# A change to a kernel

A Trainium2 kernel in raw Bass. Each change is traced through the code before it is run; then its result is given, and at the end why.

## The inputs

From the reference program:

~~~python
kernel_name = 'mk_gps_d1_gnn_r8_fb7c90'
~~~

The reference program's inputs, by name, type and shape:

~~~text
x: float32 [12500, 256]
src: int32 [200000]
dst: int32 [200000]
edge_type_16: int32 [200000]
L0_gnn_relvectors: float32 [16, 256]
L0_gnn_w_ih: float32 [768, 256]
L0_gnn_w_hh: float32 [768, 256]
L0_gnn_b_ih: float32 [768]
L0_gnn_b_hh: float32 [768]
L0_mix_Wq: float32 [256, 256]
L0_mix_bq: float32 [256]
L0_mix_Wk: float32 [256, 256]
L0_mix_bk: float32 [256]
L0_mix_Wv: float32 [256, 256]
L0_mix_bv: float32 [256]
L0_mix_Wo: float32 [256, 256]
L0_mix_bo: float32 [256]
L0_mix_W1: float32 [256, 1024]
L0_mix_b1: float32 [1024]
L0_mix_W2: float32 [1024, 256]
L0_mix_b2: float32 [256]
L0_mix_ln1_g: float32 [256]
L0_mix_ln1_b: float32 [256]
L0_mix_ln2_g: float32 [256]
L0_mix_ln2_b: float32 [256]
L0_ffn_Wr: float32 [256, 8]
L0_ffn_br: float32 [8]
L0_ffn_W1: float32 [8, 256, 256]
L0_ffn_b1: float32 [8, 256]
L0_ffn_g1: float32 [8, 256]
L0_ffn_be1: float32 [8, 256]
L0_ffn_m1: float32 [8, 256]
L0_ffn_v1: float32 [8, 256]
L0_ffn_W2: float32 [8, 256, 256]
L0_ffn_b2: float32 [8, 256]
L0_ffn_g2: float32 [8, 256]
L0_ffn_be2: float32 [8, 256]
L0_ffn_m2: float32 [8, 256]
L0_ffn_v2: float32 [8, 256]
L0_ffn_Wo: float32 [8, 256, 256]
L0_ffn_bo: float32 [8, 256]
~~~

## The kernel

This version passes the check below. Parts that the changes do not touch are left out, as marked.

~~~python
from contextlib import ExitStack
import concourse.bass as bass
from concourse import mybir
ALU = mybir.AluOpType
ACT = mybir.ActivationFunctionType
AX = mybir.AxisListType
F32 = mybir.dt.float32
F32R = mybir.dt.float32r
F16 = mybir.dt.float16
I32 = mybir.dt.int32
P = 128
N, D = 12500, 256
KT = D // P
TPG = 4
G = TPG * P
GROUPS = -(-N // G)
PAIRS = GROUPS // 2
NP = GROUPS * G
# ... lines 19 to 22 left out
SA, SB = 2, 14
SUPER = GROUPS * (SA + SB)
EP = SUPER * SC * P
RELS = 16
# ... lines 27 to 32 stand in the diff
DEN_EPS = 1e-6
PAIR = 2048.0
RT = N // P + 1
RW = D + RELS
MW = 2 * D + RELS
VALID = N - (GROUPS - 1) * G
# ... lines 39 to 44 stand in the diff
    if not isinstance(value, int) or value > 0:
        eng.wait_ge(sem, value)
# ... lines 47 to 53 left out
def rsqrt(dve, y, v, t, done, base):
    dve.wait_ge(done, base)
    dve.tensor_scalar(y.bitcast(I32), v.bitcast(I32), -0.5, 1597463007.0,
                      ALU.mult, ALU.add).then_inc(done, 1)
    k = base + 1
    for _ in range(NEWTON):
        dve.wait_ge(done, k)
        dve.scalar_tensor_tensor(t, y, -0.5, y, ALU.mult, ALU.mult).then_inc(done, 1)
        dve.wait_ge(done, k + 1)
        dve.tensor_tensor(t, t, v, ALU.mult).then_inc(done, 1)
# ... lines 64 to 73 stand in the diff
    dve.wait_ge(done, base + 1)
    dve.sem_inc(done, 1)
    for j in range(TPG):
        ins = dve.bn_aggr(w["mv"][:, j, :], w["st"][:, j, :])
    ins.then_inc(done, 1)
# ... lines 79 to 94 stand in the diff
    return ap.unsqueeze(1).broadcast_to([ap.shape[0], n, ap.shape[1]])
# ... lines 96 to 98 left out
    def sb(self, name, shape, dt):
        return self.ctx.enter_context(self.nc.sbuf_tensor(f"{self.phase}_{name}", shape, dt))
    def ps(self, name, shape):
        return self.ctx.enter_context(self.nc.psum_tensor(f"{self.phase}_ps_{name}", shape, F32))
    def sem(self, name):
        return self.ctx.enter_context(self.nc.semaphore(f"{self.phase}_{name}"))
def norm_phase(nc, a, d, keep):
    with ExitStack() as ctx:
        m = Names(nc, ctx, "norm")
        x = [m.sb(f"x{u}", [P, TPG, D], F32) for u in range(2)]
        xn = [m.sb(f"xn{u}", [P, TPG, D], F32) for u in range(2)]
        pair = [m.sb(f"pair{u}", [P, TPG, 2, D], F16) for u in range(2)]
        xT = [m.sb(f"xT{u}", [P, KT, G], F32) for u in range(2)]
# ... lines 112 to 114 left out
        ends_all = m.sb("ends_all", [P, 2, SUPER], F32)
        psT = [m.ps(f"T{u}", [P, KT, G]) for u in range(2)]
        x_in = [m.sem(f"x_in{u}") for u in range(2)]
# ... lines 118 to 128 left out
        with nc.Block() as block:
# ... lines 130 to 157 left out
            def _(dve):
# ... lines 159 to 173 left out
                def low_half(g, u):
                    dve.wait_ge(high_done, g + 1)
                    dve.scalar_tensor_tensor(pair[u][:, :, 0, :], xn[u][:, :, :], PAIR,
                                             pair[u][:, :, 1, :], ALU.mult, ALU.subtract
# ... lines 178 to 194 stand in the diff
            def _(pool):
                pool.memset(keep["red"][:, :, :], 0.0)
                pool.wait_ge(ends_done, 1)
                pool.partition_all_reduce(ends_all[:, :, :].rearrange("p a s -> p (a s)"),
                                          ends[:, :, :].rearrange("p a s -> p (a s)"), P,
                                          bass.bass_isa.ReduceOp.max).then_inc(reduced, 1)
# ... lines 201 to 230 left out
def super_a(i, u, q):
# ... lines 232 to 240 stand in the diff
        wkv = m.sb("wkv", [P, KT, 2 * D], F32)
        wq = m.sb("wq", [P, KT, D], F32)
        wo = m.sb("wo", [P, KT, D], F32)
# ... lines 244 to 257 stand in the diff
        hot = m.sb("hot", [P, 2, SC, P], F16)
        xT = [m.sb(f"xT{u}", [P, KT, G], F32) for u in range(2)]
        xn = m.sb("xn", [P, TPG, D], F32)
        ex = m.sb("ex", [P, G], F32)
        qphi = m.sb("qphi", [P, KT, G], F32)
        x1T = m.sb("x1T", [P, KT, G], F32)
        h = m.sb("h", [P, FT, G], F32)
# ... lines 265 to 278 stand in the diff
        pbf = pb[:, :, :].rearrange("p (b j) d -> p b (j d)", b=2)
# ... lines 280 to 285 stand in the diff
        edge_b_in = [m.sem(f"edge_b_in{u}") for u in range(2)]
# ... lines 287 to 289 left out
        summed = m.sem("summed")
# ... lines 291 to 308 stand in the diff
                def edges_a(g, u):
                    sp.dma_start(edge_a[u][:, :, :, :], a["edges_a"][g]).then_inc(edge_a_in[u], 16)
                def edges_b(g, u):
                    sp.dma_start(edge_b[u][:, :, :, :], a["edges_b"][g]).then_inc(edge_b_in[u], 16)
                edges_a(0, 0)
                edges_b(0, 0)
                sp.dma_start(xT[0][:, :, :], d["xnT"][0]).then_inc(xT_in[0], 16)
# ... lines 316 to 327 left out
                sp.dma_start(xT[1][:, :, :], d["xnT"][1]).then_inc(xT_in[1], 16)
                def group_b(g, u, i, more):
                    if more:
                        wait(sp, super_done, 0 if isinstance(g, int) and g == 0
                             else g * SB + GROUPS * SA)
                        edges_b(g + 1, 1 - u)
                        sp.wait_ge(att, ATT * (g + 1))
                        sp.wait_ge(x1_mm, g + 1)
                        sp.dma_start(xn[:, :, :], rows(d["xn"], g + 1)).then_inc(xn_in, 16)
# ... lines 337 to 348 stand in the diff
                sp.dma_start(rows(d["mid"], GROUPS - 1), out[0]).then_inc(stored, 16)
                sp.wait_ge(stored, 16 * GROUPS)
            @block.gpsimd
            def _(pool):
                def gather(c, edge, edge_in):
                    pool.wait_ge(edge_in[c.u], 16 * (c.i + 1))
# ... lines 355 to 370 left out
            def _(pe):
                visit = pe.alloc_register("pe_visit")
# ... lines 373 to 379 stand in the diff
                        pe.wait_ge(hot_ready, v + 1)
                        pe.wait_ge(added, v + 1)
                        to = seg[:, bass.ds(v % 2, 1), :].rearrange("p a d -> p (a d)")
                        on = hot[:, bass.ds(v % 2, 1), :, :].rearrange("p a c n -> p (a c) n")
                        for k in range(SC):
                            pe.matmul(to[:, 0:RW], on[:, k, :], msg[c.ring][:, k, D:MW],
                                      start=(k == 0), stop=False)
                            ins = pe.matmul(to[:, 0:D], on[:, k, :], msg[c.ring][:, k, 0:D],
                                            start=False, stop=(k == SC - 1))
                        ins.then_inc(summed, 1)
                        pe.reg_add(visit, visit, 1)
                    pe.drain().then_inc(super_done, 1)
# ... lines 392 to 395 left out
                def group_a(g, u, i, more):
# ... lines 397 to 403 left out
                    def accumulate(j):
# ... lines 405 to 409 left out
                        for b in range(KT):
                            ins = pe.matmul(acc[:, b, 0:P + 1], kphi[j % 2][0:n, b * P:(b + 1) * P],
                                            va[j % 2][0:n, b, 0:P + 1], start=False, stop=last,
                                            skip_group_check=True)
# ... lines 414 to 425 left out
                def query(g, b):
                    if b == 0:
                        pe.wait_ge(xT_in[1], 16 * (PAIRS + 1 + g))
                        wait(pe, q_act, KT * g)
                        wait(pe, h_done, FT * (g - 1))
                    for k in range(KT):
# ... lines 432 to 456 stand in the diff
                                               keep["ident"][:, :])
                    ins.then_inc(x1_mm, 1)
                def feed(g, f, more):
                    if f == 0:
                        pe.wait_ge(x1T_done, KT * (g + 1))
                    if f == 2:
                        if more:
                            pe.wait_ge(q_act, KT * (g + 2))
                        else:
                            pe.wait_ge(h_done, FT * g)
                    if f >= 4:
                        pe.wait_ge(h_done, FT * g + f - 3)
                    for k in range(KT):
                        ins = pe.matmul(ring[f % 4], w1[:, k, f * P:(f + 1) * P], x1T[:, k, :],
                                        start=(k == 0), stop=(k == KT - 1))
                    ins.then_inc(ff1_mm, 1)
                def feed_back(g, j, more):
# ... lines 474 to 480 stand in the diff
                                        start=(k == 0), stop=(k == FT - 1))
                    if j == TPG - 1:
                        ins.then_inc(ff2_mm, 1)
# ... lines 484 to 491 stand in the diff
                    segment(super_b(i, u, 0))
# ... lines 493 to 500 left out
                    segment(super_b(i, u, 3))
                    feed(g, 2, more)
# ... lines 503 to 515 stand in the diff
                    segment(super_b(i, u, 8))
# ... lines 517 to 524 left out
            def _(act):
                feats = "(k p) n -> p k n"
                for t, src in ((wkv[:, :, :], a["w_kv"].rearrange(feats, p=P)),
                               (bkv[:, :], a["b_kv"].partition_broadcast(P)),
                               (keep["iota"][:, :], a["iota"].partition_broadcast(P)),
                               (keep["base"][:, :], a["tile_base"].partition_broadcast(P)),
                               (wq[:, :, :], a["w_q"].rearrange(feats, p=P)),
# ... lines 532 to 539 stand in the diff
                act.wait_ge(set_up, 1)
# ... lines 541 to 547 left out
                def query_act(g):
                    wait(act, wo_mm, g)
                    for b in range(KT):
                        act.wait_ge(q_mm, KT * g + b + 1)
                        wait(act, qphi_done, KT * g + b)
# ... lines 553 to 566 stand in the diff
                    for k in range(KT):
                        act.activation(x1T[:, k, :], pbf[:, k, :], ACT.Identity, scale=g1[:, k:k + 1],
                                       bias=n1b[:, k:k + 1]).then_inc(x1T_done, 1)
                    if more:
# ... lines 571 to 595 stand in the diff
                for r in range(2):
                    ins = dve.memset(va[r][:, :, P:P + 2], 1.0)
                ins.then_inc(set_up, 1)
                dve.wait_ge(w_in, N_W)
                dve.wait_ge(set_up, 1)
                dve.tensor_tensor(row_res, row_n1b, row_b2, ALU.add).then_inc(set_up, 1)
                def add_last(v):
                    t = dve.snap(last, min_val=0, max_val=RT - 1)
                    dve.wait_ge(summed, v + 1)
                    dve.wait_ge(added, v + 1)
# ... lines 606 to 624 stand in the diff
                            hot[:, bass.ds(v % 2, 1), :, :].rearrange("p a c n -> p (a c) n"),
                            e[:, 1, :].unsqueeze(2).broadcast_to([P, SC, P]),
                            keep["base"][:, bass.ds(t, 1)], across(keep["iota"][:, :], SC),
                            ALU.subtract, ALU.is_equal).then_inc(hot_ready, 1)
                        add_last(v)
# ... lines 630 to 635 stand in the diff
                        wait(dve, kv_act, TPG * g + j - 1)
                        wait(dve, acc_mm, TPG * g + j - 1)
                        dve.tensor_tensor(kb[j % 2], pa[j % 2][:, 0:D], bkv[:, 0:D], ALU.add)
                        dve.tensor_tensor(va[j % 2][:, :, 0:P],
                                          pa[j % 2][:, D:2 * D].rearrange("p (b c) -> p b c", b=KT),
                                          bkv[:, D:2 * D].rearrange("p (b c) -> p b c", b=KT),
                                          ALU.add).then_inc(kv_bias, 1)
                    def phi(j):
# ... lines 644 to 649 stand in the diff
                    phi(0)
# ... lines 651 to 657 left out
                dve.wait_ge(acc_mm, TPG * (GROUPS - 1) + -(-VALID // P))
# ... lines 659 to 677 stand in the diff
                                      ).then_inc(xn_bo, 1)
                def result_in(g, u):
# ... lines 680 to 731 stand in the diff
                        query_phi(g + 1, 0)
                        query_phi(g + 1, 1)
                    edges(3)
                    if more:
# ... lines 736 to 769 stand in the diff
        m = Names(nc, ctx, "gru")
# ... lines 771 to 776 left out
        xT = [m.sb(f"xT{u}", [P, KT, G], F32) for u in range(2)]
# ... lines 778 to 781 left out
        relT = m.sb("relT", [RELS, G], F32)
# ... lines 783 to 788 stand in the diff
        p_relT = p_out[0:RELS, 0:2, :].rearrange("p a d -> p (a d)")
        w_in = [m.sem(f"w_in{s}") for s in range(2)]
        c_in = m.sem("c_in")
        w_split = m.sem("w_split")
        w_high = m.sem("w_high")
# ... lines 794 to 799 stand in the diff
             "copied", "relT_mm", "relT_done", "red_mm", "high", "x_low", "r_high", "r_low", "gates",
             "reset", "hn", "pre", "tan", "diff", "prod", "g_done", "out_mm", "sum_done"))
        feats = "(k p) n -> p k n"
        with nc.Block() as block:
            @block.sync
            def _(sp):
                sp.dma_start(raw[:, :, :], a["w_ihT"].rearrange(feats, p=P)).then_inc(w_in[0], 16)
# ... lines 807 to 814 stand in the diff
                    if more:
                        wait(sp, g_done, KT * g)
                        sp.dma_start(xT[1 - u][:, :, :], d["xnT"][g + 1]).then_inc(xT_in[1 - u], 16)
# ... lines 818 to 823 stand in the diff
                for u in range(2):
# ... lines 825 to 831 stand in the diff
# ... lines 832 to 881 left out
            def _(act):
# ... lines 883 to 901 left out
                def group(g, u, i, more):
# ... lines 903 to 905 left out
                    for b in range(KT):
# ... lines 907 to 913 left out
                        act.activation(gz[:, :], p_gate[1][:, :], ACT.Sigmoid,
                                       bias=gate_b[:, KT + b:KT + b + 1]).then_inc(reset, 1)
# ... lines 916 to 920 left out
# ... lines 921 to 927 stand in the diff
                    dve.wait_ge(w_high, s + 1)
                    dve.tensor_tensor(w_lo[s][:, :, :], raw[:, :, :], w_hi[s][:, :, :].bitcast(F32),
                                      ALU.subtract).then_inc(w_split, 1)
                def group(g, u, i, more):
                    dve.wait_ge(high, g + 1)
                    wait(dve, gates, 4 * KT * g)
                    for b in range(KT):
                        dve.tensor_tensor(x_lo[:, b, :], xT[u][:, b, :], x_hi[:, b, :].bitcast(F32),
                                          ALU.subtract).then_inc(x_low, 1)
# ... lines 937 to 940 left out
                    for b in range(KT):
# ... lines 942 to 945 left out
                        dve.scalar_tensor_tensor(gn[:, :], p_gate[3][:, :], col[:, 3 * KT + b:3 * KT + b + 1],
                                                 gr[:, :], ALU.add, ALU.mult).then_inc(hn, 1)
                        dve.wait_ge(hn, item + 1)
                        dve.tensor_tensor(gn[:, :], p_gate[2][:, :], gn[:, :], ALU.add).then_inc(pre, 1)
# ... lines 950 to 955 left out
# ... lines 956 to 963 stand in the diff
def experts_phase(nc, a, d, keep):
    with ExitStack() as ctx:
# ... lines 966 to 973 left out
        bo = m.sb("bo", [NE, D], F32)
        bn = m.sb("bn", [P, 5, 2, NE * KT], F32)
        scale, shift = m.sb("scale", [P, 2, NE * KT], F32), m.sb("shift", [P, 2, NE * KT], F32)
# ... lines 977 to 995 left out
        c_in = m.sem("c_in")
        w_high, w_low, prep = m.sem("w_high"), m.sem("w_low"), m.sem("prep")
        x_in = [m.sem(f"x_in{u}") for u in range(2)]
# ... lines 999 to 1007 left out
        SOFTMAX = 5
# ... lines 1009 to 1286 left out
def build(nc, a):
    d = {"xn": nc.dram_tensor("xn_rows", (NP, D), F32).ap(),
         "xnT": nc.dram_tensor("xn_turned", (GROUPS + 1, P, KT, G), F32).ap(),
         "pairs": nc.dram_tensor("xn_pairs", (NP, 2 * D), F16).ap(),
         "mid": nc.dram_tensor("mid_rows", (NP, D), F32).ap(),
         "all": nc.dram_tensor("all_rows", (NP, D), F32).ap()}
    with ExitStack() as ctx:
        keep = {}
        m = Names(nc, ctx, "keep")
        keep["ident"] = m.sb("ident", [P, P], F32)
        with ExitStack() as sums:
# ... lines 1298 to 1305 stand in the diff
            gru_phase(nc, a, d, keep)
        experts_phase(nc, a, d, keep)
def kernel(x, src, dst, edge_type_16, **w):
# ... lines 1309 to 1311 left out
    def get(name):
        return np.asarray(w[name])
# ... lines 1314 to 1318 left out
    edges = np.zeros((3, EP), np.int32)
# ... lines 1320 to 1323 left out
    M, F, R = "L0_mix_", "L0_ffn_", "L0_gnn_"
    b_ih, b_hh = get(R + "b_ih"), get(R + "b_hh")
    arrays = {
# ... lines 1327 to 1331 left out
        "iota": np.arange(P, dtype=np.float32),
        "tile_base": np.arange(TILES, dtype=np.float32) * P,
# ... lines 1334 to 1341 stand in the diff
        "rel": get(R + "relvectors"),
        "gru_cols": np.concatenate([columns(b_ih), columns(b_hh[2 * D:])], axis=1),
# ... lines 1344 to 1358 left out
~~~

## The check

Each version is built for the chip and then run in the instruction-level simulator with its race detector on. The run must end, and the outputs must be finite and agree with the reference within bounds. A version can fail by a data race, a semaphore race, a deadlock, NaN or inf, wrong values, a read of memory that it has not written, or a refusal by the build. The simulator fills memory that was never written with NaN and refuses most reads of bytes that still belong to an earlier tile.

## Change 1, to the kernel above

~~~diff
--- before.py
+++ after.py
@@ -27,6 +27,7 @@
 FF = 1024
 FT = FF // P
 HD = 32
+HPT = P // HD
 NE = 8
 LN_EPS = 1e-5
 BN_EPS = 1e-3
@@ -39,6 +40,7 @@
 NEWTON = 3
 RSQRT_OPS = 1 + 3 * NEWTON
 NORM_OPS = 4 + RSQRT_OPS + 1
+STAT_OPS = 4 + RSQRT_OPS + 1
 assert GROUPS % 2 == 1 and EP >= E and TILES <= P
 assert 2 * SA % RING == 0 and 2 * SB % RING == 0 and SB == 10 + TPG
 def wait(eng, sem, value):
@@ -64,10 +66,19 @@
         dve.wait_ge(done, k + 2)
         dve.scalar_tensor_tensor(y, t, 1.5, y, ALU.add, ALU.mult).then_inc(done, 1)
         k = k + 3
+def norm_stats(dve, x, w, done, base):
+    norm_scale(dve, x, w, done, base)
+    dve.wait_ge(done, base + STAT_OPS - 1)
+    dve.scalar_tensor_tensor(w["nb"][:, :], w["mv"][:, :, 0], -1.0, w["rs"][:, :],
+                             ALU.mult, ALU.mult).then_inc(done, 1)
 def norm_rows(dve, out, x, w, done, base):
-    norm_rows_a(dve, x, w, done, base)
-    norm_rows_b(dve, out, x, w, done, base)
-def norm_rows_a(dve, x, w, done, base):
+    norm_scale(dve, x, w, done, base)
+    dve.wait_ge(done, base + 4 + RSQRT_OPS)
+    for j in range(TPG):
+        ins = dve.tensor_scalar(out[:, j, :], x[:, j, :], w["mv"][:, j, 0:1], w["rs"][:, j:j + 1],
+                                ALU.subtract, ALU.mult)
+    ins.then_inc(done, 1)
+def norm_scale(dve, x, w, done, base):
     for j in range(TPG):
         ins = dve.bn_stats(w["st"][:, j, :], x[:, j, :])
     ins.then_inc(done, 1)
@@ -79,16 +90,10 @@
     dve.wait_ge(done, base + 3)
     dve.tensor_scalar(w["ve"][:, :], w["mv"][:, :, 1], LN_EPS, None, ALU.add).then_inc(done, 1)
     rsqrt(dve, w["rs"][:, :], w["ve"][:, :], w["tt"][:, :], done, base + 4)
-def norm_rows_b(dve, out, x, w, done, base):
-    dve.wait_ge(done, base + 4 + RSQRT_OPS)
-    for j in range(TPG):
-        ins = dve.tensor_scalar(out[:, j, :], x[:, j, :], w["mv"][:, j, 0:1], w["rs"][:, j:j + 1],
-                                ALU.subtract, ALU.mult)
-    ins.then_inc(done, 1)
 def norm_work(sb, name=""):
     return {"st": sb(name + "stats", [P, TPG, 6], F32), "mv": sb(name + "mean_var", [P, TPG, 2], F32),
             "ve": sb(name + "var_eps", [P, TPG], F32), "rs": sb(name + "rstd", [P, TPG], F32),
-            "tt": sb(name + "newton", [P, TPG], F32)}
+            "tt": sb(name + "newton", [P, TPG], F32), "nb": sb(name + "mean_rstd", [P, TPG], F32)}
 def rows(ap, g):
     return ap.rearrange("(g j p) d -> g p j d", j=TPG, p=P)[g]
 def across(ap, n):
@@ -178,17 +183,17 @@
                                              ).then_inc(low_done, 1)
                 each_group(dve, group)
                 dve.wait_ge(reduced, 1)
-                dve.tensor_copy(keep["count"][:, :], ends_all[:, 0, :])
-                dve.tensor_scalar(keep["first"][:, :], ends_all[:, 1, :], -1.0, None, ALU.mult
+                dve.tensor_copy(keep["reach"][:, :, 1], ends_all[:, 0, :])
+                dve.tensor_scalar(keep["reach"][:, :, 0], ends_all[:, 1, :], -1.0, None, ALU.mult
                                   ).then_inc(ends_done, 1)
                 dve.wait_ge(ends_done, 2)
-                dve.tensor_scalar(keep["count"][:, :], keep["count"][:, :], 7, None,
+                dve.tensor_scalar(keep["reach"][:, :, 1], keep["reach"][:, :, 1], 7, None,
                                   ALU.logical_shift_right)
-                dve.tensor_scalar(keep["first"][:, :], keep["first"][:, :], 7, None,
+                dve.tensor_scalar(keep["reach"][:, :, 0], keep["reach"][:, :, 0], 7, None,
                                   ALU.logical_shift_right).then_inc(ends_done, 1)
                 dve.wait_ge(ends_done, 3)
-                dve.scalar_tensor_tensor(keep["count"][:, :], keep["count"][:, :], 1.0,
-                                         keep["first"][:, :], ALU.add, ALU.subtract
+                dve.scalar_tensor_tensor(keep["reach"][:, :, 1], keep["reach"][:, :, 1], 1.0,
+                                         keep["reach"][:, :, 0], ALU.add, ALU.subtract
                                          ).then_inc(ends_done, 1)
                 dve.wait_ge(ends_done, 4)
             @block.gpsimd
@@ -232,9 +237,8 @@
     return Super(0, 2 * SA, i, SA * u + q, u, q)
 def super_b(i, u, q):
     return Super(GROUPS * SA, 2 * SB, i, SB * u + q, u, q)
-ATT = 1 + NORM_OPS + 2
-ATT_N = 1 + NORM_OPS
-END = 1 + NORM_OPS + 3
+ATT = 1 + STAT_OPS + 2
+END = 1 + STAT_OPS + 1
 def mix_phase(nc, a, d, keep):
     with ExitStack() as ctx:
         m = Names(nc, ctx, "mix")
@@ -244,14 +248,14 @@
         w1 = m.sb("w1", [P, KT, FF], F32)
         w2 = m.sb("w2", [P, FT, D], F32)
         bkv = m.sb("bkv", [P, 2 * D], F32)
-        row6 = m.sb("row6", [P, 6, D], F32)
-        row_bo, row_n1b, row_b2, row_g2, row_n2b, row_g1 = (row6[:, c, :] for c in range(6))
+        row5 = m.sb("row5", [P, 5, D], F32)
+        row_bo, row_n1b, row_b2, row_g2, row_g1 = (row5[:, c, :] for c in range(5))
         row_res = row_n1b
         col = m.sb("col", [P, 3 * KT + FT], F32)
         bq, g1, n1b, b1 = (col[:, 0:KT], col[:, KT:2 * KT], col[:, 2 * KT:3 * KT], col[:, 3 * KT:])
         kvb = m.sb("kvb", [P, KT, P], F32)
-        ksb = m.sb("ksb", [P, KT, P], F32)
-        eps = m.sb("eps", [P, 1], F32)
+        ksb = m.sb("ksb", [P, KT, HPT], F32)
+        rec = m.sb("rec", [P, TPG, KT, HPT], F32)
         edge_a = [m.sb(f"edge_a{u}", [P, SA, 3, SC], I32) for u in range(2)]
         edge_b = [m.sb(f"edge_b{u}", [P, SB, 3, SC], I32) for u in range(2)]
         msg = [m.sb(f"msg{r}", [P, SC, MW], F16) for r in range(RING)]
@@ -265,14 +269,14 @@
         out0 = m.sb("out", [P, TPG, D], F32)
         w, w2nd = norm_work(m.sb), norm_work(m.sb, "2nd_")
         out = [out0[:, :, :], wkv[:, :, :].rearrange("p k (a d) -> p (k a) d", a=2)]
-        z = bkv[:, :]
-        x = xT[0][:, :, :].rearrange("p k (a d) -> p (k a) d", a=2)
+        aT = [bkv[:, :], ex[:, :]]
+        attn = qphi[:, :, :].rearrange("p k (a d) -> p (k a) d", a=2)
         kb = [h[:, r, 0:D] for r in (0, 1)]
         va = [h[:, 2 + r, 0:KT * (P + 2)].rearrange("p (b c) -> p b c", b=KT) for r in (0, 1)]
         kex = [h[:, 4 + r, 0:D] for r in (0, 1)]
         kre = [h[:, 4 + r, D:2 * D] for r in (0, 1)]
         kphi = [h[:, 6 + r, 0:D] for r in (0, 1)]
-        zero, ones = qphi[:, 0, 0:P], x1T[:, 0, 0:HD]
+        zero = qphi[:, 0, 0:P]
         pa = [m.ps(f"pa{r}", [P, G]) for r in range(2)]
         pb = m.ps("pb", [P, TPG, D])
         pc = m.ps("pc", [P, TPG, D])
@@ -280,6 +284,7 @@
         pcf = pc[:, :, :].rearrange("p (b j) d -> p b (j d)", b=2)
         ring = [pbf[:, 0, :], pbf[:, 1, :], pa[0][:, :], pa[1][:, :]]
         seg = m.ps("seg", [P, 2, 2 * D])
+        den = seg[:, 0, RW:RW + TPG * KT * HPT].rearrange("p (j b h) -> p j b h", j=TPG, b=KT)
         acc = pcf[:, 0, 0:KT * (P + 2)].rearrange("p (b c) -> p b c", b=KT)
         w_in = m.sem("w_in")
         edge_a_in = [m.sem(f"edge_a_in{u}") for u in range(2)]
@@ -291,18 +296,19 @@
         added = m.sem("added")
         super_done = m.sem("super_done")
         xT_in = [m.sem(f"xT_in{u}") for u in range(2)]
-        xn_in, x_in = m.sem("xn_in"), m.sem("x_in")
+        xn_in = m.sem("xn_in")
         set_up = m.sem("set_up")
         kv_mm, kv_bias, kv_act, kphi_done, acc_mm = (
             m.sem(n) for n in ("kv_mm", "kv_bias", "kv_act", "kphi_done", "acc_mm"))
         heads_done = m.sem("heads_done")
-        q_mm, q_act, qphi_done, nd_mm, den_done, rec_done, attn_done, wo_mm = (
-            m.sem(n) for n in ("q_mm", "q_act", "qphi_done", "nd_mm", "den_done", "rec_done",
-                               "attn_done", "wo_mm"))
+        q_mm, q_act, qphi_done, nd_mm, rec_done, attn_done, turn_mm, aT_done, wo_mm = (
+            m.sem(n) for n in ("q_mm", "q_act", "qphi_done", "nd_mm", "rec_done", "attn_done",
+                               "turn_mm", "aT_done", "wo_mm"))
+        att_norm, end_norm = m.sem("att_norm"), m.sem("end_norm")
         xn_bo, att, x1_mm, x1T_done, ff1_mm, h_done, ff2_mm, end, stored = (
             m.sem(n) for n in ("xn_bo", "att", "x1_mm", "x1T_done", "ff1_mm", "h_done", "ff2_mm",
                                "end", "stored"))
-        N_W = 16 * 11
+        N_W = 16 * 10
         with nc.Block() as block:
             @block.sync
             def _(sp):
@@ -337,12 +343,9 @@
                     if not (isinstance(g, int) and g >= GROUPS - 2):
                         sp.wait_ge(q_mm, KT * (g + 2))
                         sp.dma_start(xT[1][:, :, :], d["xnT"][g + 2]).then_inc(xT_in[1], 16)
-                    if isinstance(g, int) and g == 0:
-                        sp.dma_start(x, rows(a["x"], 0)).then_inc(x_in, 16)
-                    else:
+                    if not (isinstance(g, int) and g == 0):
                         sp.wait_ge(end, END * g)
                         sp.dma_start(rows(d["mid"], g - 1), out[1 - u]).then_inc(stored, 16)
-                        sp.dma_start(x, rows(a["x"], g)).then_inc(x_in, 16)
                 each_group(sp, group_b)
                 sp.wait_ge(xT_in[1], 16 * (PAIRS + GROUPS + 1))
                 sp.wait_ge(end, END * GROUPS)
@@ -373,7 +376,8 @@
                 pe.reg_mov(visit, 0)
                 pe.sem_inc(summed, 1)
                 def segment(c):
-                    count = pe.value_load(keep["count"][0:1, bass.ds(c.s, 1)], min_val=1, max_val=RT)
+                    count = pe.value_load(keep["reach"][0:1, bass.ds(c.s, 1), 1], min_val=1,
+                                          max_val=RT)
                     with pe.Fori(0, count):
                         v = pe.snap(visit)
                         pe.wait_ge(gathered[c.ring], 16 * SC * (c.turn + 1))
@@ -432,25 +436,35 @@
                         ins = pe.matmul(pa[b][:, :], wq[:, k, b * P:(b + 1) * P], xT[1][:, k, :],
                                         start=(k == 0), stop=(k == KT - 1))
                     ins.then_inc(q_mm, 1)
-                def attend(g, b):
-                    pe.wait_ge(qphi_done, KT * g + b + 1)
-                    wait(pe, attn_done, KT * g + b)
-                    if b == 0:
-                        wait(pe, end, END * (g - 2) + 1)
-                    pe.matmul(pcf[:, 0, :], kvb[:, b, :], qphi[:, b, :], start=True, stop=True)
-                    pe.matmul(pcf[:, 1, :], ksb[:, b, :], qphi[:, b, :], start=True, stop=True
-                              ).then_inc(nd_mm, 1)
+                def attend(g):
+                    pe.wait_ge(qphi_done, KT * (g + 1))
+                    wait(pe, end, END * (g - 2) + 1)
+                    for j in range(TPG):
+                        for b in range(KT):
+                            q = qphi[:, b, j * P:(j + 1) * P]
+                            pe.matmul(pc[:, j, b * P:(b + 1) * P], q, kvb[:, b, :], start=True,
+                                      stop=True, skip_group_check=True)
+                            ins = pe.matmul(den[:, j, b, :], q, ksb[:, b, :], start=True, stop=True,
+                                            skip_group_check=True)
+                    ins.then_inc(nd_mm, 1)
+                def turn_attention(g):
+                    pe.wait_ge(attn_done, g + 1)
+                    for k in range(KT):
+                        for j in range(TPG):
+                            ins = pe.transpose(pcf[:, k, j * P:(j + 1) * P],
+                                               attn[:, j, k * P:(k + 1) * P], keep["ident"][:, :])
+                    ins.then_inc(turn_mm, 1)
                 def project_out(g):
-                    pe.wait_ge(attn_done, KT * (g + 1))
+                    pe.wait_ge(aT_done, KT * (g + 1))
                     if not (isinstance(g, int) and g == 0):
                         pe.wait_ge(h_done, FT * (g - 1) + FT - 2)
                     for j in range(TPG):
                         for k in range(KT):
-                            ins = pe.matmul(pb[:, j, :], qphi[:, k, j * P:(j + 1) * P], wo[:, k, :],
+                            ins = pe.matmul(pb[:, j, :], aT[k][:, j * P:(j + 1) * P], wo[:, k, :],
                                             start=(k == 0), stop=(k == KT - 1))
                     ins.then_inc(wo_mm, 1)
                 def turn(g):
-                    pe.wait_ge(att, ATT * g + ATT_N)
+                    pe.wait_ge(att_norm, g + 1)
                     for k in range(KT):
                         for j in range(TPG):
                             ins = pe.transpose(pbf[:, k, j * P:(j + 1) * P], xn[:, j, k * P:(k + 1) * P],
@@ -474,7 +488,7 @@
                     if j == 0:
                         pe.wait_ge(h_done, FT * (g + 1))
                         if more:
-                            pe.wait_ge(attn_done, KT * (g + 2))
+                            pe.wait_ge(aT_done, KT * (g + 2))
                         wait(pe, end, END * (g - 1) + 1)
                     for k in range(FT):
                         ins = pe.matmul(pc[:, j, :], h[:, k, j * P:(j + 1) * P], w2[:, k, :],
@@ -484,8 +498,8 @@
                 pe.wait_ge(heads_done, 1)
                 query(0, 0)
                 query(0, 1)
-                attend(0, 0)
-                attend(0, 1)
+                attend(0)
+                turn_attention(0)
                 project_out(0)
                 def group_b(g, u, i, more):
                     turn(g)
@@ -503,13 +517,13 @@
                     feed(g, 3, more)
                     segment(super_b(i, u, 4))
                     if more:
-                        attend(g + 1, 0)
+                        attend(g + 1)
+                    segment(super_b(i, u, 5))
                     feed(g, 4, more)
-                    segment(super_b(i, u, 5))
                     feed(g, 5, more)
-                    if more:
-                        attend(g + 1, 1)
                     segment(super_b(i, u, 6))
+                    if more:
+                        turn_attention(g + 1)
                     feed(g, 6, more)
                     segment(super_b(i, u, 7))
                     feed(g, 7, more)
@@ -532,8 +546,7 @@
                                (wo[:, :, :], a["w_o"].rearrange(feats, p=P)),
                                (w1[:, :, :], a["w_ff1"].rearrange(feats, p=P)),
                                (w2[:, :, :], a["w_ff2"].rearrange(feats, p=P)),
-                               (row6[:, 0:5, :], a["rows5"].partition_broadcast(P)),
-                               (row_g1, a["ln1_g"].partition_broadcast(P)),
+                               (row5[:, :, :], a["mix_rows"].partition_broadcast(P)),
                                (col[:, :], a["mix_cols"])):
                     act.dma_start(t, src).then_inc(w_in, 16)
                 act.wait_ge(w_in, N_W)
@@ -553,14 +566,20 @@
                         act.activation(ex[:, :], pa[b][:, :], ACT.Exp, bias=bq[:, b:b + 1])
                         act.activation(qphi[:, b, :], pa[b][:, :], ACT.Relu, bias=bq[:, b:b + 1]
                                        ).then_inc(q_act, 1)
-                def denominator(g, b):
-                    k = KT * g + b
-                    act.wait_ge(nd_mm, k + 1)
-                    wait(act, attn_done, k)
-                    act.activation(z, pcf[:, 1, :], ACT.Identity, bias=eps[:, :]).then_inc(den_done, 1)
+                def turn_out(g):
+                    act.wait_ge(turn_mm, g + 1)
+                    wait(act, wo_mm, g)
+                    for k in range(KT):
+                        act.activation(aT[k], pcf[:, k, :], ACT.Copy).then_inc(aT_done, 1)
+                def apply_norm(rowsets, wk, chain, value, done):
+                    act.wait_ge(chain, value)
+                    for j in range(TPG):
+                        ins = act.activation(rowsets[:, j, :], rowsets[:, j, :], ACT.Identity,
+                                             scale=wk["rs"][:, j:j + 1], bias=wk["nb"][:, j:j + 1])
+                    ins.then_inc(done, 1)
                 query_act(0)
-                denominator(0, 0)
-                denominator(0, 1)
+                turn_out(0)
+                apply_norm(xn, w, att, 1 + STAT_OPS, att_norm)
                 def group_b(g, u, i, more):
                     act.wait_ge(x1_mm, g + 1)
                     wait(act, ff1_mm, FT * g)
@@ -571,25 +590,28 @@
                         query_act(g + 1)
                     wait(act, ff2_mm, g)
                     for f in range(FT):
-                        if f == 4 and more:
-                            denominator(g + 1, 0)
-                        if f == 6 and more:
-                            denominator(g + 1, 1)
+                        if f == 6:
+                            if more:
+                                turn_out(g + 1)
                         act.wait_ge(ff1_mm, FT * g + f + 1)
                         act.activation(h[:, f, :], ring[f % 4], ACT.Relu, bias=b1[:, f:f + 1]
                                        ).then_inc(h_done, 1)
+                        if f == 5 and not (isinstance(g, int) and g == 0):
+                            apply_norm(out[1 - u], w2nd, end, END * (g - 1) + 1 + STAT_OPS, end_norm)
+                    if more:
+                        apply_norm(xn, w, att, ATT * (g + 1) + 1 + STAT_OPS, att_norm)
                 each_group(act, group_b)
+                apply_norm(out[0], w2nd, end, END * (GROUPS - 1) + 1 + STAT_OPS, end_norm)
             @block.vector
             def _(dve):
                 visit = dve.alloc_register("dve_visit")
                 tile = dve.alloc_register("dve_tile")
+                count = dve.alloc_register("dve_count")
                 last = dve.alloc_register("dve_last")
                 dve.reg_mov(visit, 0)
                 dve.reg_mov(last, 0)
                 dve.sem_inc(added, 1)
                 dve.memset(zero, 0.0)
-                dve.memset(ones, 1.0)
-                dve.memset(eps[:, :], DEN_EPS)
                 dve.memset(kvb[:, :, :], 0.0)
                 dve.memset(ksb[:, :, :], 0.0)
                 dve.memset(seg[:, 1, 0:RW], 0.0)
@@ -606,19 +628,18 @@
                     red = keep["red"][:, bass.ds(t, 1), :].rearrange("p a d -> p (a d)")
                     was = seg[:, bass.ds((v + 1) % 2, 1), 0:RW].rearrange("p a d -> p (a d)")
                     dve.tensor_tensor(red, was, red, ALU.add).then_inc(added, 1)
-                def segment(c, edge, edge_in):
-                    first = dve.value_load(keep["first"][0:1, bass.ds(c.s, 1)], min_val=0,
-                                           max_val=RT - 1)
-                    count = dve.value_load(keep["count"][0:1, bass.ds(c.s, 1)], min_val=1,
-                                           max_val=RT)
-                    dve.reg_mov(tile, first)
+                def load_reach(s):
+                    dve.load([tile, count], keep["reach"][0:1, bass.ds(s, 1), :]
+                             .rearrange("p a d -> p (a d)"))
+                def segment(c, edge, edge_in, last_one=False):
+                    visits = dve.snap(count, min_val=1, max_val=RT)
                     dve.wait_ge(edge_in[c.u], 16 * (c.i + 1))
                     wait(dve, super_done, c.s - (RING - 1))
                     e = edge[c.u][:, c.q, :, :]
                     dve.tensor_tensor(msg[c.ring][:, :, 2 * D:MW],
                                       e[:, 2, :].unsqueeze(2).broadcast_to([P, SC, RELS]),
                                       across(keep["iota"][:, 0:RELS], SC), ALU.is_equal)
-                    with dve.Fori(0, count):
+                    with dve.Fori(0, visits):
                         v = dve.snap(visit)
                         t = dve.snap(tile, min_val=0, max_val=RT - 1)
                         dve.scalar_tensor_tensor(
@@ -630,6 +651,8 @@
                         dve.reg_mov(last, tile)
                         dve.reg_add(visit, visit, 1)
                         dve.reg_add(tile, tile, 1)
+                    if not last_one:
+                        load_reach(c.s + 1)
                 def group_a(g, u, i, more):
                     def bias(j):
                         dve.wait_ge(kv_mm, TPG * g + j + 1)
@@ -644,6 +667,8 @@
                         dve.wait_ge(kv_act, TPG * g + j + 1)
                         dve.scalar_tensor_tensor(kphi[j % 2], kex[j % 2], 1.0, kre[j % 2],
                                                  ALU.min, ALU.add).then_inc(kphi_done, 1)
+                    if isinstance(g, int) and g == 0:
+                        load_reach(0)
                     segment(super_a(i, u, 0), edge_a, edge_a_in)
                     bias(0)
                     bias(1)
@@ -659,19 +684,24 @@
                 for b in range(KT):
                     for r in range(0, P, HD):
                         dve.tensor_copy(kvb[r:r + HD, b, r:r + HD], acc[r:r + HD, b, r:r + HD])
-                        ins = dve.tensor_scalar(ksb[r:r + HD, b, r:r + HD], ones[r:r + HD, :],
-                                                acc[r:r + HD, b, P:P + 1], None, ALU.mult)
+                        ins = dve.tensor_copy(ksb[r:r + HD, b, r // HD:r // HD + 1],
+                                              acc[r:r + HD, b, P:P + 1])
                 ins.then_inc(heads_done, 1)
                 def query_phi(g, b):
                     dve.wait_ge(q_act, KT * g + b + 1)
                     dve.scalar_tensor_tensor(qphi[:, b, :], ex[:, :], 1.0, qphi[:, b, :],
                                              ALU.min, ALU.add).then_inc(qphi_done, 1)
-                def attention(g, b):
-                    k = KT * g + b
-                    dve.wait_ge(den_done, k + 1)
-                    dve.reciprocal(z, z).then_inc(rec_done, 1)
-                    dve.wait_ge(rec_done, k + 1)
-                    dve.tensor_tensor(qphi[:, b, :], pcf[:, 0, :], z, ALU.mult).then_inc(attn_done, 1)
+                def attention(g):
+                    dve.wait_ge(nd_mm, g + 1)
+                    dve.tensor_scalar(rec[:, :, :, :], den, DEN_EPS, None, ALU.add).then_inc(rec_done, 1)
+                    dve.wait_ge(rec_done, 2 * g + 1)
+                    dve.reciprocal(rec[:, :, :, :], rec[:, :, :, :]).then_inc(rec_done, 1)
+                    dve.wait_ge(rec_done, 2 * g + 2)
+                    dve.tensor_tensor(attn.rearrange("p j (h c) -> p (j h) c", c=HD),
+                                      pc[:, :, :].rearrange("p j (h c) -> p (j h) c", c=HD),
+                                      rec[:, :, :, :].rearrange("p j b h -> p (j b h)").unsqueeze(2)
+                                      .broadcast_to([P, TPG * KT * HPT, HD]), ALU.mult
+                                      ).then_inc(attn_done, 1)
                 def residual(g):
                     dve.wait_ge(xn_in, 16 * (g + 1))
                     dve.tensor_tensor(xn[:, :, :], xn[:, :, :], across(row_bo, TPG), ALU.add
@@ -680,52 +710,38 @@
                     dve.wait_ge(ff2_mm, g + 1)
                     dve.wait_ge(att, ATT * (g + 1))
                     dve.tensor_tensor(out[u], pc[:, :, :], out[u], ALU.add).then_inc(end, 1)
-                def result_norm_a(g, u):
+                def result_norm(g, u):
                     dve.wait_ge(end, END * g + 1)
-                    norm_rows_a(dve, out[u], w2nd, end, END * g + 1)
-                def result_norm_b(g, u):
-                    base = END * g + 1
-                    norm_rows_b(dve, out[u], out[u], w2nd, end, base)
-                    base = base + NORM_OPS
-                    dve.wait_ge(end, base)
+                    norm_stats(dve, out[u], w2nd, end, END * g + 1)
+                def result_gain(g, u):
+                    dve.wait_ge(end_norm, g + 1)
+                    dve.wait_ge(end, END * g + 1 + STAT_OPS)
                     dve.tensor_tensor(out[u], out[u], across(row_g2, TPG), ALU.mult).then_inc(end, 1)
-                def result_end(g, u):
-                    base = END * g + 1 + NORM_OPS
-                    dve.wait_ge(end, base + 1)
-                    dve.tensor_tensor(out[u], out[u], across(row_n2b, TPG), ALU.add).then_inc(end, 1)
-                    dve.wait_ge(end, base + 2)
-                    dve.wait_ge(x_in, 16 * (g + 1))
-                    dve.tensor_tensor(out[u], out[u], x, ALU.add).then_inc(end, 1)
                 def attended(g):
                     dve.wait_ge(wo_mm, g + 1)
                     dve.wait_ge(xn_bo, g + 1)
                     dve.tensor_tensor(xn[:, :, :], pb[:, :, :], xn[:, :, :], ALU.add).then_inc(att, 1)
-                def attended_norm_a(g):
                     dve.wait_ge(att, ATT * g + 1)
-                    norm_rows_a(dve, xn, w, att, ATT * g + 1)
-                def attended_norm_b(g):
-                    norm_rows_b(dve, xn, xn, w, att, ATT * g + 1)
+                    norm_stats(dve, xn, w, att, ATT * g + 1)
                 residual(0)
                 for b in range(KT):
                     query_phi(0, b)
-                for b in range(KT):
-                    attention(0, b)
+                attention(0)
                 attended(0)
-                attended_norm_a(0)
-                attended_norm_b(0)
                 def group_b(g, u, i, more):
                     zeroth = isinstance(g, int) and g == 0
                     def edges(q):
-                        segment(super_b(i, u, q), edge_b, edge_b_in)
+                        segment(super_b(i, u, q), edge_b, edge_b_in, not more and q == SB - 1)
                     edges(0)
                     if not zeroth:
                         result_in(g - 1, 1 - u)
-                    dve.wait_ge(att, ATT * g + ATT_N)
+                    dve.wait_ge(att_norm, g + 1)
+                    dve.wait_ge(att, ATT * g + 1 + STAT_OPS)
                     wait(dve, stored, 16 * (g - 1))
                     dve.tensor_tensor(out[u], xn[:, :, :], across(row_g1, TPG), ALU.mult
                                       ).then_inc(att, 1)
                     edges(1)
-                    dve.wait_ge(att, ATT * g + ATT_N + 1)
+                    dve.wait_ge(att, ATT * g + 2 + STAT_OPS)
                     dve.tensor_tensor(out[u], out[u], across(row_res, TPG), ALU.add).then_inc(att, 1)
                     edges(2)
                     if more:
@@ -736,34 +752,24 @@
                         residual(g + 1)
                     edges(4)
                     if not zeroth:
-                        result_norm_a(g - 1, 1 - u)
+                        result_norm(g - 1, 1 - u)
                     edges(5)
                     if more:
-                        attention(g + 1, 0)
-                    edges(6)
-                    if more:
-                        attention(g + 1, 1)
-                    edges(7)
+                        attention(g + 1)
+                    for q in (6, 7, 8):
+                        edges(q)
                     if not zeroth:
-                        result_norm_b(g - 1, 1 - u)
-                    edges(8)
-                    if not zeroth:
-                        result_end(g - 1, 1 - u)
+                        result_gain(g - 1, 1 - u)
                     edges(9)
                     if more:
                         attended(g + 1)
-                        attended_norm_a(g + 1)
-                    edges(10)
-                    if more:
-                        attended_norm_b(g + 1)
-                    for q in range(11, SB):
+                    for q in range(10, SB):
                         edges(q)
                 each_group(dve, group_b)
                 add_last(dve.snap(visit))
                 result_in(GROUPS - 1, 0)
-                result_norm_a(GROUPS - 1, 0)
-                result_norm_b(GROUPS - 1, 0)
-                result_end(GROUPS - 1, 0)
+                result_norm(GROUPS - 1, 0)
+                result_gain(GROUPS - 1, 0)
                 dve.wait_ge(end, END * GROUPS)
 def gru_phase(nc, a, d, keep):
     with ExitStack() as ctx:
@@ -783,6 +789,8 @@
         gr, gz, gn = m.sb("gr", [P, G], F32), m.sb("gz", [P, G], F32), m.sb("gn", [P, G], F32)
         gT = m.sb("gT", [P, KT, G], F32)
         mid = [m.sb(f"mid{u}", [P, TPG, D], F32) for u in range(2)]
+        x = m.sb("x", [P, TPG, D], F32)
+        shift = m.sb("shift", [P, D], F32)
         p_red = m.ps("red", [P, KT, G])
         p_gate = [m.ps(f"gate{q}", [P, G]) for q in range(4)]
         p_out = m.ps("out", [P, TPG, D])
@@ -794,6 +802,7 @@
         bias_sum = m.sem("bias_sum")
         xT_in = [m.sem(f"xT_in{u}") for u in range(2)]
         mid_in = [m.sem(f"mid_in{u}") for u in range(2)]
+        x_in, x_sum = m.sem("x_in"), m.sem("x_sum")
         stored = [m.sem(f"stored{u}") for u in range(2)]
         (copied, relT_mm, relT_done, red_mm, high, x_low, r_high, r_low, gates, reset, hn, pre, tan,
          diff, prod, g_done, out_mm, sum_done) = (m.sem(n) for n in (
@@ -807,8 +816,10 @@
                 sp.dma_start(rel[:, :], a["rel"]).then_inc(c_in, 16)
                 sp.dma_start(col[:, :], a["gru_cols"]).then_inc(c_in, 16)
                 sp.dma_start(gate_b[:, :], a["gru_gate_cols"]).then_inc(c_in, 16)
+                sp.dma_start(shift[:, :], a["ln2_b"].partition_broadcast(P)).then_inc(c_in, 16)
                 sp.dma_start(xT[0][:, :, :], d["xnT"][0]).then_inc(xT_in[0], 16)
                 sp.dma_start(mid[0][:, :, :], rows(d["mid"], 0)).then_inc(mid_in[0], 16)
+                sp.dma_start(x[:, :, :], rows(a["x"], 0)).then_inc(x_in, 16)
                 sp.wait_ge(w_split, 1)
                 sp.dma_start(raw[:, :, :], a["w_hhT"].rearrange(feats, p=P)).then_inc(w_in[1], 16)
                 def group(g, u, i, more):
@@ -818,6 +829,8 @@
                         wait(sp, stored[1 - u], 16 * i if u == 0 else 16 * (i + 1))
                         sp.dma_start(mid[1 - u][:, :, :], rows(d["mid"], g + 1)
                                      ).then_inc(mid_in[1 - u], 16)
+                        sp.wait_ge(x_sum, 2 * g + 1)
+                        sp.dma_start(x[:, :, :], rows(a["x"], g + 1)).then_inc(x_in, 16)
                     sp.wait_ge(sum_done, g + 1)
                     sp.dma_start(rows(d["all"], g), mid[u][:, :, :]).then_inc(stored[u], 16)
                 each_group(sp, group)
@@ -825,7 +838,7 @@
                     sp.wait_ge(stored[u], 16 * (PAIRS + 1 - u))
             @block.tensor
             def _(pe):
-                pe.wait_ge(c_in, 48)
+                pe.wait_ge(c_in, 64)
                 pe.wait_ge(w_split, 2)
                 def messages(g):
                     pe.wait_ge(copied, g + 1)
@@ -921,7 +934,7 @@
                 each_group(act, group)
             @block.vector
             def _(dve):
-                dve.wait_ge(c_in, 48)
+                dve.wait_ge(c_in, 64)
                 dve.tensor_tensor(gate_b[:, :], gate_b[:, :], col[:, 0:2 * KT], ALU.add
                                   ).then_inc(bias_sum, 1)
                 for s in range(2):
@@ -956,8 +969,15 @@
                         dve.tensor_tensor(gT[:, b, :], gT[:, b, :], gz[:, :], ALU.mult).then_inc(prod, 1)
                         dve.wait_ge(prod, item + 1)
                         dve.tensor_tensor(gT[:, b, :], gT[:, b, :], gn[:, :], ALU.add).then_inc(g_done, 1)
+                    dve.wait_ge(mid_in[u], 16 * (i + 1))
+                    dve.wait_ge(x_in, 16 * (g + 1))
+                    dve.tensor_tensor(mid[u][:, :, :], mid[u][:, :, :], x[:, :, :], ALU.add
+                                      ).then_inc(x_sum, 1)
+                    dve.wait_ge(x_sum, 2 * g + 1)
+                    dve.tensor_tensor(mid[u][:, :, :], mid[u][:, :, :], across(shift[:, :], TPG), ALU.add
+                                      ).then_inc(x_sum, 1)
+                    dve.wait_ge(x_sum, 2 * g + 2)
                     dve.wait_ge(out_mm, g + 1)
-                    dve.wait_ge(mid_in[u], 16 * (i + 1))
                     dve.tensor_tensor(mid[u][:, :, :], p_out[:, :, :], mid[u][:, :, :], ALU.add
                                       ).then_inc(sum_done, 1)
                 each_group(dve, group)
@@ -1298,8 +1318,7 @@
             s = Names(nc, sums, "keep")
             keep["iota"] = s.sb("iota", [P, P], F32)
             keep["base"] = s.sb("base", [P, TILES], F32)
-            keep["first"] = s.sb("first", [P, SUPER], I32)
-            keep["count"] = s.sb("count", [P, SUPER], I32)
+            keep["reach"] = s.sb("reach", [P, SUPER, 2], I32)
             keep["red"] = s.sb("red", [P, TILES, RW], F32)
             norm_phase(nc, a, d, keep)
             mix_phase(nc, a, d, keep)
@@ -1334,8 +1353,8 @@
         "w_kv": np.concatenate([get(M + "Wk"), get(M + "Wv")], axis=1),
         "b_kv": np.concatenate([get(M + "bk"), get(M + "bv")]),
         "w_q": get(M + "Wq"), "w_o": get(M + "Wo"), "w_ff1": get(M + "W1"), "w_ff2": get(M + "W2"),
-        "rows5": np.stack([get(M + n) for n in ("bo", "ln1_b", "b2", "ln2_g", "ln2_b")]),
-        "ln1_g": get(M + "ln1_g"),
+        "mix_rows": np.stack([get(M + n) for n in ("bo", "ln1_b", "b2", "ln2_g", "ln1_g")]),
+        "ln2_b": get(M + "ln2_b"),
         "mix_cols": np.concatenate([columns(get(M + n)) for n in ("bq", "ln1_g", "ln1_b", "b1")], axis=1),
         "w_ihT": np.ascontiguousarray(get(R + "w_ih").T),
         "w_hhT": np.ascontiguousarray(get(R + "w_hh").T),
~~~

### Trace

1. Hunks in order.
- `HPT` = 4. `STAT_OPS` = 4+10+1 = 15.
- `norm_stats` adds `nb` = -mean*rstd. `norm_rows` is refolded and `norm_work` gains `nb`.
- `keep["first"]`/`keep["count"]` become `keep["reach"][:, s, 0/1]`.
- `ATT` = 1+15+2 = 18, `END` = 1+15+1 = 17.
- `row6` becomes `row5`. `ksb` shrinks to [P,2,4], `rec` is new, and `eps`, `ones`, `z` and `x` go.
- `aT` aliases `bkv` and `ex`; `attn` aliases `qphi`.
- `den` is a PSUM view inside `seg[:, 0, RW:...]`.
- New semaphores are `turn_mm`, `aT_done`, `att_norm`, `end_norm`; `x_in` and `den_done` leave mix. `N_W` = 160.
- SP drops the x load. PE gets `attend(g)` and `turn_attention(g)`.
- ACT gets `turn_out` and `apply_norm`. DVE gets `load_reach`, one `attention(g)`, `result_norm`, `result_gain`.
- The gru phase adds x and `shift`, with `x_in` and `x_sum`; its `c_in` waits become 64. The host arrays follow.

2. Norm counts. `norm_scale` increments for bn_stats, `sem_inc`, bn_aggr and var+eps (4), then rsqrt 10: base+14. `norm_stats` waits `base + STAT_OPS - 1` = base+14 and makes base+15. For `end`: result_in 1, stats 15, gain 1, which is 17 = END. For `att`: 1, 15, gain and residual 2, which is 18 = ATT. The counts agree.

3. Weights. The ACT loads are wkv, bkv, iota, base, wq, wo, w1, w2, row5, col: 10 transfers, 160. `mix_rows` order bo, ln1_b, b2, ln2_g, ln1_g equals the unpacking order `row_bo, row_n1b, row_b2, row_g2, row_g1`. In gru the constants are rel, col, gate_b and shift, 64. Those are right.

4. Reach. The DVE writes lane 1 from ends_all 0 and lane 0 from ends_all 1, shifts both, then forms the count, each with `ends_done` waits. `dve.load([tile, count], ...)` takes (first, count) in that order. After the Fori advances `tile`, `load_reach(c.s + 1)` reloads it; `last` was copied earlier. The final segment skips the load when `not more and q == SB - 1`. s = 0 is loaded by `if isinstance(g, int) and g == 0`. Nothing stale is used.

5. Attention values. `q` is [128 features, 128 queries] and kvb[:, b, :] is [128,128]; output rows are queries, columns b*128 on. ksb column h holds the sum for partitions 32h to 32h+31, other columns being memset to 0. den is [P,4,2,4] = 32 columns, 272 to 303, inside the 512 of one bank. The broadcast over 32 columns per head matches (j b h) order. Values are sound.

6. Could the start flag of the den matmuls damage an open accumulation? The PSUM page of the Trainium skill says a starting matmul clears written-bits over the whole bank. In `segment` each group runs from k = 0 to `stop=(k == SC - 1)` inside one visit, and `attend` is called between segments on the same PE. No group is open, and finished data stay. So the `seg` sums survive.

7. Alias checks. `attn` overwrites qphi only after `nd_mm`, the end of PE's qphi reads. `turn_out` writes bkv and ex after `turn_mm`, which follows `attn_done`, which follows `query_phi`'s ex reads on DVE. The next `query_act` has `wait(act, wo_mm, g)`, so project_out has read ex. pc: attend waits `end` for result_in, turn_attention waits `attn_done`, feed_back waits `aT_done`. These hold.

8. Deadlock. ACT at f = 6 waits turn_mm; PE issues turn_attention after feed 5, which needs only h_done 8g+2. attn_done needs DVE past edges(5), and PE has already placed segment 5. `end_norm` at f = 5 needs result_norm after edges(4), earlier on DVE. result_gain after edges(8) needs h activations 0 to 5, whose feeds do not wait for it. No cycle appears.

9. Now the bank of `den`. `seg` is [P,2,512] F32, so seg[:, 0, :] is one 2 KiB bank and seg[:, 1, :] the next. Visit v writes bank v % 2 through `to = seg[:, bass.ds(v % 2, 1), :]`, and DVE reads bank (v+1) % 2 in add_last. That parity keeps PE and DVE on different banks. Does anything keep it so for `den`, which always lies in bank 0?

10. DVE side: `edges(5)` then `attention(g + 1)`. Take the last visit of segment 5 with v = 100. DVE increments hot_ready to 101, then add_last(100) waits `summed` 101. Since `pe.sem_inc(summed, 1)` starts it at 1, this means visits 0 to 99 are done, not visit 100. `added` started at 1 too, so PE's visit 100 waits `added` 101, reached by add_last(99). PE may therefore start visit 100 on hot_ready and write bank 0 with 2*SC matmuls. DVE finishes add_last(100) on bank 1, finds `nd_mm` already met, and runs `dve.tensor_scalar(rec[:, :, :, :], den, ...)`, reading bank 0. No wait separates the two; the next DVE wait on visit 100 is summed 102 in add_last(101), after attention. Columns 0:272 and 272:304 are disjoint, but the PSUM page says the collision is by bank and quadrant, not address.

11. With v odd the last visit goes to bank 1, so does parity spare this read? The visit number is a running register over data-dependent counts, and 22 looped groups call attention. No line fixes its parity.

12. The write side of `den`. Segment 4's last visit v even: PE increments `summed` to v+2 and goes straight to `attend(g + 1)`, writing den in bank 0. DVE, at the first visit of edges(5), has add_last(v+1) with `dve.wait_ge(summed, v + 2)` and reads bank v % 2 = 0. `attend` waits on qphi_done and an old `end` value only, not `added`. This pair is also unordered, and its timing is tight, both being released by the same event. With v odd, add_last(v) reads bank 0 and attend is not held behind it either.

13. Gru. `x_sum` 2g+1 frees x for the next load; the three adds to mid wait on x_sum 2g+1 and 2g+2, and the store waits `sum_done`. Clean.

14. Weighing. Counts, values and waits elsewhere hold. The new `den` slice shares a bank with the double-buffered segment sums while PE and DVE run one visit apart, so for either parity of the visit a matmul write and a DVE read in one bank and quadrant lack an order. The forecast is a PSUM bank conflict between segment or attend matmuls and the DVE's reads of `seg`.

Verdict before the run: it fails with a data race (chance of passing: 23 in 100).

### Result

The version failed with a data race.

~~~text
PsumBankConflict: PSUM bank conflict (core 0): PE WRITE(mix_ps_seg) and the earlier DVE READ(mix_ps_seg) both use PSUM bank 6, partitions 0-31, and nothing orders them: the earlier instruction is DVE instruction #1129 and engine PE is only synchronized with DVE instructions through #1128.
Prior Instruction I-9859 : DVE TensorTensor out=[dt.float32@keep_red_set:R[DVE_tmp_9872][[27200, 128], [1, 272]]] in=[dt.float32@mix_ps_seg_set:R[DVE_tmp_9866][[1024, 128], [1, 272]], dt.float32@keep_red_set:R[DVE_tmp_9872][[27200, 128], [1, 272]]] op=AluOpType.add  update:S[mix_added]++1
Current Instruction I-3258 :  PE Matmult out=[dt.float32@mix_ps_seg_set+272:[[1024, 128], [1, 4]]] in=[dt.float32@mix_ksb_set:[[8, 128], [1, 4]], dt.float32@mix_qphi_set:[[1024, 128], [1, 128]]] start_tensor_calc=True stop_tensor_calc=True tile_size=(128, 128) tile_position=(0, 0) 
~~~

## Trying a fix

Step 12 found this, in its odd case: `attend`'s `den` matmul (offset 272) against `add_last`'s 272-column read, DVE #1129, with PE synchronized only through #1128. `attend` must wait for `added`. Its even case and step 10's need `attention` before the next segment's visits.

~~~diff
--- before.py
+++ after.py
@@ -439,4 +439,5 @@
                 def attend(g):
                     pe.wait_ge(qphi_done, KT * (g + 1))
+                    pe.wait_ge(added, pe.snap(visit) + 1)
                     wait(pe, end, END * (g - 2) + 1)
                     for j in range(TPG):
@@ -754,7 +755,7 @@
                     if not zeroth:
                         result_norm(g - 1, 1 - u)
+                    if more:
+                        attention(g + 1)
                     edges(5)
-                    if more:
-                        attention(g + 1)
                     for q in (6, 7, 8):
                         edges(q)
~~~

After n visits `added` reaches n + 1 once DVE has read every sum due, so `attend` follows those reads. Attention waits `nd_mm` before `edges(5)`, and PE's next `seg` write needs that segment's `hot_ready`, which covers both parities. `attend` needs nothing from segment 5, so no cycle appears. The risks are one more PE register and a second fault, such as a `c_in` count in left-out gru lines. Chance of passing: 80 in 100.

The patched version passed the check.

The message shows that `attend` lacked an order after DVE's last add. The wait on `added` gives that order, and the version that has it passed, so the patch cures the fault; the patched version was not run on a chip. The moved `attention`, which closes the even case of step 12 and the pair of step 10, was not tested alone. Among what is given up are `attend` beside DVE's last add, also for even v where that add reads bank 1, and segment 5's visits beside `attention`. `den` stays in `seg`; the risk named for left-out gru lines did not show.

## Why change 1 failed

The PSUM page of the Trainium skill keeps two engines apart by bank and quadrant, not by address, and the message applies the same rule. The page measured a collision error and wrong reads even for disjoint columns, so a chip would be harmed whenever the two overlap in time (not run). Before the change only visits wrote `seg` on PE, and each waited for `added` and wrote the bank that DVE's current add did not read.

The trace in hindsight. The forecast was right. Step 12 decided it: "With v odd, add_last(v) reads bank 0 and attend is not held behind it either" is the pair that best fits the message, though the printed operands hold the bank in a register, so the parity is inferred from the instruction count. The pair of step 10, segment 5's matmuls against DVE's read of `den`, is a second conflict by the code. The run stopped at another pair, so it was never seen alone. The patched version lacks it because `attention` now comes before `edges(5)`, whose `hot_ready` releases those matmuls. That version ended its run, but with the waits placed otherwise, so it does not test step 8's deadlock reasoning for the failing order.

To carry over. When a change places a small PSUM result in the unused columns of a double-buffered bank, list every other engine's access to that bank in the quadrants that the result touches, whatever its columns and for both buffer parities. Then find the wait, or the chain of waits, that orders each against the new write and the new read.
